# A change to a kernel

A Trainium2 kernel in raw Bass. Each change is traced through the code before it is run; then its result is given, and at the end why.

## The inputs

The reference program's inputs, by name, type and shape:

~~~text
x: float32 [8, 128, 512]
ctx_4096: float32 [8, 128, 512]
pos_BxS2: int32 [8, 128]
mask_BxSxS2_ik0: int32 [8, 128, 128]
mask_1x1xSxS2_ff0: float32 [1, 1, 128, 128]
mask_SxS2_bk0: bool [128, 128]
g_xattn: float32 [4]
g_ffn: float32 [4]
L0_xattn_Wq: float32 [512, 4096]
L0_xattn_Wk: float32 [512, 1024]
L0_xattn_Wv: float32 [512, 1024]
L0_xattn_Wo: float32 [4096, 512]
L0_ffn_base_W: float32 [512, 512]
L0_ffn_gate_W: float32 [28, 512]
L0_ffn_lora_A: float32 [28, 8, 512]
L0_ffn_lora_B: float32 [28, 512, 8]
L1_xattn_q_proj_w: float32 [4096, 512]
L1_xattn_k_proj_w: float32 [1024, 512]
L1_xattn_v_proj_w: float32 [1024, 512]
L1_xattn_o_proj_w: float32 [512, 4096]
L1_xattn_q_norm_w: float32 [128]
L1_xattn_k_norm_w: float32 [128]
L1_ffn_qweight: int32 [512, 512]
L1_ffn_scales: float32 [8192, 1]
L1_ffn_zeros: float32 [8192, 1]
L1_ffn_bias: float32 [512]
L2_xattn_w_q: float32 [512, 512]
L2_xattn_w_k: float32 [128, 512]
L2_xattn_w_v: float32 [128, 512]
L2_xattn_w_out: float32 [512, 512]
L2_ffn_gate_w: float32 [16, 512]
L2_ffn_w_gate_up: float32 [16, 256, 512]
L2_ffn_w_down: float32 [16, 512, 128]
L2_ffn_shared_w_gate_up: float32 [1024, 512]
L2_ffn_shared_w_down: float32 [512, 512]
L3_xattn_Wq: float32 [4096, 512]
L3_xattn_Wk: float32 [1024, 512]
L3_xattn_Wv: float32 [1024, 512]
L3_xattn_Wo: float32 [512, 4096]
L3_xattn_q_norm_w: float32 [128]
L3_xattn_k_norm_w: float32 [128]
L3_ffn_gate_w: float32 [8, 512]
L3_ffn_gate_b: float32 [8]
L3_ffn_expert_w: float32 [8, 512, 512]
L3_ffn_expert_b: float32 [8, 512]
~~~

## The kernel

This version passes the check below. Parts that the changes do not touch are left out, as marked.

~~~python
from collections import defaultdict
from contextlib import ExitStack
import numpy as np
import concourse.bass as bass
from concourse import mybir
F32 = mybir.dt.float32
F32R = mybir.dt.float32r
I32 = mybir.dt.int32
U8 = mybir.dt.uint8
BF16 = mybir.dt.bfloat16
ALU = mybir.AluOpType
ACT = mybir.ActivationFunctionType
AX = mybir.AxisListType.X
P = 128
NB = 8
T = NB * P
D = 512
CH = D // P
G = 8
R = 4
HG = R * P
# ... lines 22 to 29 left out
E2, SHARED_TILES = 16, 4
E3 = 8
TOP2 = 2
TILES2 = TOP2 * T // P + E2 - 1
TILES3 = T // P + E3 - 1
CLEAR = 512
BATCHES = ((0, 6), (6, NB))
# ... lines 37 to 41 left out
LO_ROW = 32
HL = E0 * RANK
# ... lines 44 to 49 left out
SCALE = float(P) ** -0.5
BLOCK = 32
BLOCKS = P // BLOCK
# ... lines 53 to 58 stand in the diff
        self.sem, self.by, self.made, self.numbers, self.counting = sem, by, 0, {}, True
    def of(self, key):
        return self.sem, self.by * (self.numbers.get(key, 0) if self.counting else self.numbers[key])
    def now(self, key):
        self.made += 1
        if self.counting:
            self.numbers[key] = self.made
        assert self.numbers[key] == self.made, key
        return self.sem, self.by
# ... lines 68 to 73 left out
class Schedule:
# ... lines 75 to 77 left out
        self.plan, self.landing, self.asked = [], [], 0
# ... lines 79 to 81 left out
        self.order = []
        self.first, self.units, self.five, self.tables = {}, {}, {}, {}
# ... lines 84 to 88 left out
    def at(self, i, order, name, *args, needs=(), frees=()):
        self.events[i].append((order, len(self.events[i]), name, args, needs, frees))
    def need(self, rows, i, order, kind="float"):
        numbers = [self.asked + m for m in range(len(rows))]
        self.asked += len(rows)
        self.plan.extend((i, order, n, half, kind, row) for n, row in zip(numbers, rows)
                         for half in range(2 if kind in ("float", "quantised") else 1))
        return numbers
    def norm(self, i, stage, b, late=False):
# ... lines 98 to 109 left out
    def attention(self, layer, first, base):
        lag = 6
        units = [(g, b) for g in range(G) for b in range(NB)]
        self.first[layer], self.units[layer] = first, units
        for u, (g, b) in enumerate(units):
# ... lines 115 to 124 left out
                    needs=[five[2], self.ctx[b]])
            self.at(i, 45 if ahead else 70, "project", layer, u, needs=five[0:2],
# ... lines 127 to 150 stand in the diff
    def small_heads(self, first, base):
        self.first[2] = first
# ... lines 153 to 190 left out
        low = self.need([base], done_at[0] + 1, 72)
# ... lines 192 to 212 left out
        first = done_at[-1] + 3
# ... lines 214 to 264 left out
    def ffn3(self, done_at, _):
# ... lines 266 to 274 left out
        first = done_at[-1] + 2
# ... lines 276 to 282 left out
        for j in range(EXTRA3):
            self.at(first + max(0, j - 2), 12, "fetch_weights3", j)
# ... lines 285 to 291 stand in the diff
            if s % 2 == 0:
                if KINDS[layer] == "plain":
# ... lines 294 to 314 left out
        self.plan.sort(key=lambda x: x[:4])
# ... lines 316 to 343 left out
        item = self.landing[0]
# ... lines 345 to 362 left out
    def run(self):
        one = {*self.ctx.values(), self.routers}
        self.fetch(-1)
        for n, order in enumerate((13, 14, 17, 18, 20, 21, 22)):
# ... lines 367 to 372 left out
            self.at(2 + n, 8, "late_constants", n)
        self.at(3, 71.5, "make_constants")
# ... lines 375 to 381 stand in the diff
                    now, engine = args
# ... lines 383 to 406 left out
def build(nc, io, out, sublayers=8):
    with ExitStack() as ctx:
        def sb(name, shape, dt=F32):
            return ctx.enter_context(nc.sbuf_tensor(name, shape, dt))
        def pb(name, width):
            return ctx.enter_context(nc.psum_tensor(name, [P, width], F32))
        signals = []
        def signal(name, by=1):
            signals.append(Signal(ctx.enter_context(nc.semaphore(name)), by))
            return signals[-1]
        plan = Schedule(sublayers)
        X = sb("X", [P, NB, XW])
        qk = sb("qk", [P, (R + 1) * P])
        sq = sb("sq", [P, (R + 1) * P])
        qT = [sb(f"qT_{k}", [P, HG], F32R) for k in "hl"]
# ... lines 422 to 428 stand in the diff
        pT = [sb(f"pT_{k}", [P, HG], F32R) for k in "hl"]
        oT = [sb(f"oT_{k}", [P, HG], F32R) for k in "hl"]
        tables = sb("tables", [P, NB, P])
        mask13 = sb("mask13", [P, P])
        mask2u = sb("mask2u", [P, P], U8)
# ... lines 434 to 447 stand in the diff
        pw = sb("pw", [P, 8])
# ... lines 449 to 453 left out
        nmx = sb("nmx", [P, 4, R])
# ... lines 455 to 458 left out
        with ExitStack() as until_last_layer:
            def early(name, shape, dt):
                return until_last_layer.enter_context(nc.sbuf_tensor(name, shape, dt))
# ... lines 462 to 469 left out
                mask0 = until_small_heads.enter_context(nc.sbuf_tensor("mask0", [P, NB, P], BF16))
# ... lines 471 to 477 left out
        before, ones = (mid[:, k * P:(k + 1) * P] for k in range(2, 4))
# ... lines 479 to 482 left out
        def f32(ap):
            return ap.bitcast(F32)
        def cols(n, width=P):
            return slice(n * width, (n + 1) * width)
# ... lines 487 to 531 left out
        kbd2 = [ring_slot(slot) for slot, _, _ in plan.lent[0:2]]
# ... lines 533 to 535 left out
        probs2 = [m[:, k, :] for m in (W, S) for k in range(2)]
        slots_x = nc.dram_tensor("slots_x", (E2 * T, XW), F32).ap()
# ... lines 538 to 557 stand in the diff
            signal(n) for n in ("ln_turned", "low", "low_turned", "ffn0", "ffn1", "logits", "gate_up", "down"))
        expanded = signal("expanded")
        ranked, counted, rows_turned, tile_done = (
            signal(n) for n in ("ranked", "counted", "rows_turned", "tile_done"))
        pv2 = signal("pv2")
# ... lines 563 to 569 stand in the diff
        den_summed2 = signal("den_summed2")
        const, stat, normed_x, xnT_lo, dequant, v_lo, summed, normed, roped_v, qT_lo, kT_lo = (
# ... lines 572 to 579 left out
        onehot_made, slot_made, tabled = (signal(n) for n in ("onehot", "slot", "tabled"))
        blocks_made, p_split = signal("blocks"), signal("p_split")
# ... lines 582 to 588 stand in the diff
        cleared, dispatch_in = signal("cleared", 16), signal("dispatch_in", 16)
        y_stored = [signal(f"y_stored{k}", 16) for k in range(2)]
        scattered = [signal(f"scattered{b}", 16) for b in range(4)]
        consts2_in = [signal(f"consts2_in{k}", 16) for k in range(2)]
        rows_in = [signal(f"rows_in{k}", 16) for k in range(4)]
        weight_in = [signal(f"weight_in{k}", 16) for k in range(4)]
        scales_in, cols_in = signal("scales_in", 16), signal("cols_in", 16)
        x_in = [signal(f"x_in{b}", 16) for b in range(NB)]
        small = {n: signal(f"{n}_in", 16) for n in ("ident", "g_xattn", "g_ffn", "pos", "mask0", "mask13", "mask2", "norm_w0",
                                                    "norm_w1", "norm_w2", "norm_w3", "groupmask", "gate_b", "rev", "bias")}
        def unit(layer, u):
            g, b = plan.units[layer][u]
            at = plan.first[layer] + u
            return KINDS[layer], g, b, at % 2, at % VSLOTS
# ... lines 603 to 610 left out
        def per_head(ap):
            return ap.rearrange("p (r k) -> p r k", r=R)
        def blocks_first(ap):
            return ap.rearrange("p (j h q) -> p h j q", j=BLOCKS, q=BLOCK)
        def by_block(ap):
            return ap.rearrange("p (i r q) -> p r i q", i=BLOCKS, q=BLOCK)
        def heads_first(ap):
            return ap.rearrange("p (r i q) -> p r i q", i=BLOCKS, q=BLOCK)
        def turned_keys(ap):
# ... lines 620 to 630 stand in the diff
            n, half, row = item["piece"], item["half"], item["row"]
# ... lines 632 to 680 left out
        def tensor_program(pe):
# ... lines 682 to 727 left out
            def turn_q(layer, u):
                kind, g, b, k, vs = unit(layer, u)
# ... lines 730 to 733 left out
                bank, name = key_bank(layer, u)
                bank_free(name)
# ... lines 736 to 742 stand in the diff
                    pe.matmul(B_s[:, cols(r, 2 * P)], qT[0][:, cols(r)], kT_both[:, :], start=True, stop=False)
                    t = pe.matmul(B_s[:, cols(2 * r)], qT[1][:, cols(r)], kT[0], start=False, stop=True)
                t.then_inc(*scored.now((layer, u)))
                read["sc"] = read["kT"] = sc_read.of((layer, u))
            def turn_p(layer, u):
# ... lines 748 to 1007 left out
        def scalar_program(act):
            v_reader, sq_reader, W_reader, S_reader, qT_reader, oT_reader, pT_reader, spare_reader = {}, [], {}, {}, [], [], [], []
            def copy(dst, src, scale=1.0):
                return act.activation(dst, src, ACT.Copy, scale=scale)
            def load_x(b):
                act.dma_start(X[:, b, 0:D], io["x"][b]).then_inc(*x_in[b].now(0))
            def load_small(name, dst, src):
                act.dma_start(dst, src).then_inc(*small[name].now(0))
            def rows(vec):
                return vec.partition_broadcast(P)
            def prologue():
# ... lines 1019 to 1021 left out
                load_small("mask0", S[:, :, :].rearrange("p s n -> p (s n)").bitcast(I32), io["mask0"])
            def late_constants(part):
# ... lines 1024 to 1030 stand in the diff
                    load_small("mask13", mask13[:, :], io["mask13"])
                else:
# ... lines 1033 to 1048 left out
            def split(i):
                item = plan.items[i]
                if item["kind"] == "quantised":
# ... lines 1052 to 1057 stand in the diff
                copy(halves(item)[0], landing_place(item)).then_inc(*piece_hi.now(i))
            def project(layer, u):
                kind, g, b, k, vs = unit(layer, u)
                act.wait_ge(*qkv.of((layer, u)))
# ... lines 1062 to 1072 left out
            def turn_q(layer, u):
                act.wait_ge(*qk_turned.of((layer, u)))
                for sem, value in qT_reader:
                    act.wait_ge(sem, value)
# ... lines 1077 to 1091 stand in the diff
                    act.wait_ge(*qk_turned.of(b - 1))
                else:
# ... lines 1094 to 1099 stand in the diff
                    act.wait_ge(*ffn1_done.of(NB - 1))
                if b > 1:
                    act.wait_ge(*v_group2.of((b - 2, G - 1)))
                copy(vall2[b % 2][0], B_qkv[:, HG + P:HG + 2 * P]).then_inc(*v_hi.now(b))
# ... lines 1104 to 1125 left out
            def turn_p2(c):
# ... lines 1127 to 1130 left out
                elif c % 2 == 0 and plan.lent[2 + p][1]:
                    by, key = plan.lent[2 + p][1]
# ... lines 1133 to 1135 left out
            def copy_o2(b):
                act.wait_ge(*pv2.of((4 * b + 3, 1)))
                for sem, value in oT_reader:
                    act.wait_ge(sem, value)
                copy(oT[0][:, :], B_oT[:, :]).then_inc(*oT_hi.now(b))
# ... lines 1141 to 1164 stand in the diff
                    W_reader[k] = [p_turned.of((layer, u))]
# ... lines 1166 to 1168 left out
            def turn_p(layer, u):
# ... lines 1170 to 1187 left out
            def low(b, part):
                if part == 0:
# ... lines 1190 to 1192 left out
                    copy(hs[:, b % 2, :], B_pt[:, 0:HL]).then_inc(*low_copied.now(b))
                if part == 5:
                    act.wait_ge(*low_gap.of(b))
# ... lines 1196 to 1201 stand in the diff
                spare_reader[:] = [ffn0_done.of(b)]
            def route2(b):
                act.wait_ge(*logits.of(("ffn2", b)))
# ... lines 1205 to 1266 left out
            def turn3(t):
# ... lines 1268 to 1270 left out
                elif t == 0:
                    act.wait_ge(*logits.of(("ffn3", NB - 1)))
                copy(xT3[t % 4], turn_banks3[t % 2][0][:, :]).then_inc(*rows_hi.now(t))
# ... lines 1274 to 1286 stand in the diff
                if route.made:
                    dve.wait_ge(route.sem, route.made)
            def stepped(ins):
                ins.then_inc(*route.now(route.made))
            def fill_mask0():
                dve.wait_ge(*small["mask0"].of(0))
                dve.tensor_scalar(mask0[:, :, :], S[:, :, :].rearrange("p s (b k) -> p (s b) k", k=P).bitcast(I32), 0.0,
                                  HIDE, ALU.is_equal, ALU.mult).then_inc(*const.now("mask0"))
# ... lines 1295 to 1301 stand in the diff
                dve.tensor_tensor(bias[:, :].rearrange("p (a n) -> p a n", n=P), same, same, ALU.subtract
                                  ).then_inc(*const.now("bias_zero"))
                dve.wait_ge(*small["bias"].of(0))
# ... lines 1305 to 1307 left out
                lo = bias[LO_ROW:LO_ROW + E3 + 1, :]
                sub(lo, biases[LO_ROW:, :], f32(lo)).then_inc(*const.now("bias_lo"))
            def ln_stats(stage, b):
# ... lines 1311 to 1321 left out
            def ln_apply(stage, b):
                _, mean, scale = mean_and_rstd(stage, b)
# ... lines 1324 to 1329 stand in the diff
                if stage == "ffn3":
                    return
# ... lines 1332 to 1335 left out
            def split(i):
# ... lines 1337 to 1350 left out
            def project(layer, u):
# ... lines 1352 to 1366 left out
                elif kind == "rope":
# ... lines 1368 to 1371 left out
                    if u < NB:
                        dve.wait_ge(*rope_in[b].of(0))
                    if u:
                        dve.wait_ge(*roped.of((layer, u - 1)))
# ... lines 1376 to 1382 stand in the diff
                    sub(lo, B_unit[:, HG + P:HG + 2 * P], f32(hi)).then_inc(*v_lo.now((layer, u)))
            def normalise(layer, u):
                kind, g, b, k, vs = unit(layer, u)
# ... lines 1386 to 1392 stand in the diff
                                  unit_bank(layer, u)[0][:, 0:HG + P].rearrange("p (h d) -> p h d", d=P),
                                  rn[:, k, 0:R + 1].unsqueeze(2).to_broadcast([P, R + 1, P]), ALU.mult
                                  ).then_inc(*normed.now((layer, u)))
            def fill_tables():
                dve.wait_ge(*small["mask2"].of(0))
                dve.wait_ge(*small["ident"].of(0))
                dve.tensor_copy(ident_r, ident[:, :])
                dve.tensor_scalar(mask2, mask2u[:, :], -1.0, -HIDE, ALU.add, ALU.mult).then_inc(*mask2_made.now(0))
# ... lines 1401 to 1420 stand in the diff
                dve.tensor_reduce(nmx[:, k, :], S3, AX, ALU.max, negate=True).then_inc(*maxed.now((layer, u)))
# ... lines 1422 to 1425 left out
            def turn_p(layer, u):
                dve.wait_ge(*pT_hi.of((layer, u)))
                sub(pT[1][:, :], B_pt[:, :], f32(pT[0][:, :])).then_inc(*pT_lo.now((layer, u)))
            def blocks_p(layer, u):
# ... lines 1430 to 1538 left out
            def ffn0(b):
                dve.wait_ge(*ffn0_done.of(b))
                add_to_x(b, ffn0_bank(b)[0], gates[:, 4:5], ("ffn0", b))
            def fill_pick():
# ... lines 1543 to 1548 stand in the diff
                add_to_x(b, B_qkv[:, 0:D], gates[:, 5:6], ("ffn1", b))
            def choose2(batch, part):
# ... lines 1551 to 1555 left out
                order = rev[:, 0:E2].unsqueeze(1).to_broadcast([P, n, E2])
# ... lines 1557 to 1601 left out
                dve.tensor_copy(slot2_i[:, :, at], slot2[:, :, at]).then_inc(*slot_made.now(("ffn2", batch)))
# ... lines 1603 to 1666 left out
                dve.tensor_tensor(per_row2[2], other, top, ALU.subtract).then_inc(*route_max.now("ffn2"))
# ... lines 1668 to 1674 left out
                dve.tensor_tensor(per_row2[8], per_row2[7], per_row2[3], ALU.mult).then_inc(*comb_made.now("ffn2"))
# ... lines 1676 to 1822 left out
                dve.tensor_scalar(hi, expert3[1][rows, :], lane3[rows, :], None, ALU.is_equal).then_inc(*tabled.now("hi"))
# ... lines 1824 to 1846 left out
            parts = {"fill_mask0": fill_mask0, "make_constants": make_constants, "copy_qkv2": project2, "turn_q2": turn_q2,
# ... lines 1848 to 1854 stand in the diff
                     "collect2": collect2, "up": up,
# ... lines 1856 to 1860 left out
        def pool_program(pool):
# ... lines 1862 to 1884 left out
            def project(layer, u):
# ... lines 1886 to 1895 left out
                elif kind == "rope":
# ... lines 1897 to 1899 left out
                    pool.wait_ge(*roped_v.of((layer, u)))
# ... lines 1901 to 1919 stand in the diff
                    pool.wait_ge(*small["groupmask"].of(0))
                if b > 1:
                    pool.wait_ge(*scored.of(2 * R * (b - 2) + 2 * R - 1))
                elif plan.lent[b][1]:
                    by, key = plan.lent[b][1]
# ... lines 1925 to 2017 left out
            def fetch_weights3(j):
# ... lines 2019 to 2025 left out
                sem = (*weight_in, rope_in[ROWS3])[j % 5]
# ... lines 2027 to 2029 left out
            def tile3(t):
                pool.wait_ge(*row_out.of(t))
                if t:
                    pool.wait_ge(*rope_in[(t - 1) % ROWS3].of(("out", t - 1)))
                row = rows3[t % ROWS3]
                pool.indirect_dma_start(out=out_rows, in_=row[:, 0:D], in_offset=None,
# ... lines 2036 to 2042 stand in the diff
            for name, args in plan.order:
                if name in parts:
                    parts[name](*args)
        def sync_program(sync):
# ... lines 2047 to 2075 left out
            def store_p(layer, u):
# ... lines 2077 to 2080 left out
                sync.dma_start(between_p[k].rearrange("(p n) -> p n", p=P), S[:, k, :]).then_inc(*p_stored[k].now((layer, u)))
            def load_p(layer, u):
                k = unit(layer, u)[3]
# ... lines 2084 to 2089 stand in the diff
                sync.dma_start(tables[:, :, :], io["groupcols"].partition_broadcast(P)).then_inc(*cols_in.now(0))
            def clear_slots(n):
                sync.dma_start(slots_x[n * CLEAR:(n + 1) * CLEAR, :], io["zero"]).then_inc(*cleared.now(n))
# ... lines 2093 to 2106 left out
            def fill_dispatch3():
                sync.wait_ge(*x_add.of(("ffn2", NB - 1, TOP2 - 1)))
                sync.dma_start(dispatch[:, 0:DISPATCH3], io["dispatch3"]).then_inc(*dispatch_in.now(0))
# ... lines 2110 to 2122 stand in the diff
        norm_order = [args for name, args in plan.order if name == "ln_apply"]
        ln_place = {args: n % 2 for n, args in enumerate(norm_order)}
# ... lines 2125 to 2136 left out
    return w.reshape(CH, P, -1).transpose(1, 0, 2)
def _two(w):
# ... lines 2139 to 2144 stand in the diff
    return full
def _two_rows(w):
# ... lines 2147 to 2158 left out
def _layout(i):
    pieces = _big(i["L0_xattn_Wq"], i["L0_xattn_Wk"], i["L0_xattn_Wv"], i["L0_xattn_Wo"])
    low = np.concatenate([i["L0_ffn_lora_A"].reshape(HL, D).T, i["L0_ffn_gate_W"].T], axis=1)
# ... lines 2162 to 2191 left out
        along(number)], axis=1)
# ... lines 2193 to 2198 left out
    return {
# ... lines 2200 to 2213 left out
        "g_ffn": i["g_ffn"],
        "pos": i["pos_BxS2"].T,
# ... lines 2216 to 2223 stand in the diff
        "ident": np.eye(P, dtype=np.float32),
        "groupmask": (groups[:, None] == np.arange(G)[None, :]).astype(np.float32),
# ... lines 2226 to 2233 left out
    io = {n[3:]: nc.dram_tensor(n, a.shape, mybir.dt.from_np(a.dtype), kind="ExternalInput").ap() for n, a in arrays.items()}
# ... lines 2235 to 2239 left out
~~~

## The check

Each version is built for the chip and then run in the instruction-level simulator with its race detector on. The run must end, and the outputs must be finite and agree with the reference within bounds. A version can fail by a data race, a semaphore race, a deadlock, NaN or inf, wrong values, a read of memory that it has not written, or a refusal by the build. The simulator fills memory that was never written with NaN and refuses most reads of bytes that still belong to an earlier tile.

## Change 1, to the kernel above

~~~diff
--- before.py
+++ after.py
@@ -53,6 +53,8 @@
 KINDS = ("rope", "norm", "plain", "norm")
 ASIDE = (0, 1), (0, 3), (3, 1)
 AHEAD = tuple((0, u) for u in range(1, 5))
+TURNED_BY_DMA = {(layer, u) for layer in (0, 1, 3) for u in range(NB, G * NB - 4)}
+LAST_BY_DMA = G * NB - 5
 TURNED_BY_PE = {*((0, u) for u in range(4)), *((3, u) for u in range(G * NB - 4, G * NB))}
 class Signal:
     def __init__(self, sem, by=1):
@@ -127,24 +129,39 @@
                     frees=[(n, "qkv", (layer, u), i + 0.7) for n in five[0:3]] if last else ())
             if KINDS[layer] == "norm":
                 self.at(i + 1, 6 if layer == 1 and u < NB else 10, "normalise", layer, u)
-            self.at(i + 1, 50, "turn_q", layer, u)
-            self.at(i + 1, 50, "split_k", layer, u)
-            self.at(i + 2, 40, "scores", layer, u)
-            self.at(i + 2, 41, "low_scores", layer, u)
-            self.at(i + 2, 56, "mask", layer, u)
-            self.at(i + 2, 71, "exp", layer, u)
-            self.at(i + 3, 9, "probs", layer, u)
-            if (layer, u) in TURNED_BY_PE:
-                self.at(i + lag - 2, 46 if u == 0 and (layer, 1) in AHEAD else 30, "turn_p", layer, u)
+            if (layer, u) in TURNED_BY_DMA:
+                self.at(i + 1, 10.2 if KINDS[layer] == "norm" else 11, "blocks_q", layer, u)
+                self.at(i + 1, 12, "store_q", layer, u)
+                self.at(i + 1, 72, "load_q", layer, u)
+                self.at(i + 2, 13, "split_k", layer, u)
+                self.at(i + 2, 13.5, "split_q", layer, u)
+                self.at(i + 2, 70.5, "scores", layer, u)
+                self.at(i + 3, 4, "mask", layer, u)
+                self.at(i + 3, 16, "exp", layer, u)
+                self.at(i + 3, 40, "probs", layer, u)
+                self.at(i + 3, 42, "blocks_p", layer, u)
+                self.at(i + 3, 42, "store_p", layer, u)
+                self.at(i + 3, 73, "load_p", layer, u)
+                self.at(i + 4, 45, "split_p", layer, u)
             else:
-                self.at(i + 3, 21, "blocks_p", layer, u)
-                self.at(i + 3, 21, "store_p", layer, u)
-                self.at(i + 3, 62, "load_p", layer, u)
-                self.at(i + lag - 2, 60, "split_p", layer, u)
+                self.at(i + 1, 72 if (layer, u - 1) in TURNED_BY_DMA else 50, "turn_q", layer, u)
+                self.at(i + 1, 72 if (layer, u - 1) in TURNED_BY_DMA else 50, "split_k", layer, u)
+                self.at(i + 2, 40, "scores", layer, u)
+                self.at(i + 2, 56, "mask", layer, u)
+                self.at(i + 2, 71, "exp", layer, u)
+                self.at(i + 3, 9, "probs", layer, u)
+                if (layer, u) in TURNED_BY_PE:
+                    self.at(i + lag - 2, 46 if u == 0 and (layer, 1) in AHEAD else 30, "turn_p", layer, u)
+                else:
+                    self.at(i + 3, 21, "blocks_p", layer, u)
+                    self.at(i + 3, 21, "store_p", layer, u)
+                    self.at(i + 3, 62, "load_p", layer, u)
+                    self.at(i + lag - 2, 60, "split_p", layer, u)
             self.at(i + lag - 1, 20, "times_v", layer, u)
             self.at(i + lag, 0, "attn_out", layer, u, needs=five[3:5],
                     frees=[(n, "attn_out", (layer, u), i + lag) for n in five[3:5]] if last else ())
-            self.at(i + lag, 10.5 if KINDS[layer] == "norm" else 0, "add_out", layer, u)
+            self.at(i + lag, 10.5 if KINDS[layer] == "norm" or i + lag - 1 - first in range(NB, LAST_BY_DMA + 1) else 0,
+                    "add_out", layer, u)
             if NB <= u < len(units) - NB:
                 self.steady.add(i)
         return [first + units.index((G - 1, b)) + lag for b in range(NB)]
@@ -285,7 +302,7 @@
         return done_at
     def lay_out(self, sublayers):
         self.ctx = {b: self.need([b], 1 + b, 70.5 if b else 69, "ctx")[0] for b in range(NB)}
-        self.routers = self.need([0], 40, 0, "routers")[0]
+        self.routers = self.need([0], 2 * G * NB + 10, 0, "routers")[0]
         first, row, done_at = 1, 0, [0] * NB
         for s in range(sublayers):
             layer = s // 2
@@ -375,7 +392,7 @@
         self.at(5, 74, "make_gates")
         for i in range(1, end + 1):
             for order in ((71, 90) if i < 7 else (15, 90) if i in self.steady else (5, 24, 46, 90)):
-                self.at(i, order, "next", i + order / 100, "dve" if order in (15, 46) else "pool")
+                self.at(i, order, "next", i + order / 100, "dve" if order == 46 else "pool")
         for i in range(end + 1):
             for _, _, name, args, needs, frees in sorted(self.events[i], key=lambda x: x[:2]):
                 if name == "next":
@@ -422,7 +439,10 @@
         kT_both = sb("kT", [P, 2 * P], F32R)
         kT = [kT_both[:, k * P:(k + 1) * P] for k in range(2)]
         v = [sb(f"v_{k}", [P, VSLOTS, P], F32R) for k in "hl"]
+        with ExitStack() as inner_units:
+            q_in = inner_units.enter_context(nc.sbuf_tensor("q_in", [P, BLOCKS, (R + 1) * BLOCK], F32))
         spare = [sb(f"spare_{k}", [P, 2 * P], F32R) for k in "hl"]
+        routers = [sb(f"routers_{k}", [P, CH * E2], F32R) for k in "hl"]
         hsT = [m[0:HL // 2, :] for m in spare]
         S = sb("S", [P, 2, HG])
         W = sb("W", [P, 2, HG])
@@ -434,14 +454,13 @@
         ident = sb("ident", [P, P])
         xn = sb("xn", [P, 2, XW])
         raw = sb("raw", [P, RAWS, HALF])
-        routers = [sb(f"routers_{k}", [P, CH * E2], F32R) for k in "hl"]
         bias = sb("bias", [P, D], F32R)
         pick1 = spare[1][:, P:2 * P]
         gates = sb("gates", [P, 8])
         comb = sb("comb", [P, NB, E2])
         pos = sb("pos", [P, NB], I32)
-        norm_w = sb("norm_w", [P, 4])
-        wqk = sb("wqk", [P, 2])
+        norm_w = sb("norm_w", [P, 8])
+        wqk = sb("wqk", [P, 4])
         groupmask = sb("groupmask", [P, G])
         gate_b = sb("gate_b", [P, E3])
         rev = sb("rev", [P, E0])
@@ -538,20 +557,27 @@
         out_rows = out.rearrange("b p d -> (b p) d")
         slots_y = nc.dram_tensor("slots_y", (TILES2 * P, D), F32).ap()
         between_p = [nc.dram_tensor(f"between_p{k}", (P * HG,), F32).ap() for k in range(2)]
+        between_q = [nc.dram_tensor(f"between_q{k}", (P * (HG + P),), F32).ap() for k in range(2)]
         scales = [tables[:, :, :].rearrange("p a n -> p (a n)")[:, h * HALF:(h + 1) * HALF] for h in range(2)]
         B_qkv = pb("B_qkv", 1024)
-        B_qT = pb("B_qT", 512)[:, :]
         B_s = pb("B_s", 1024)
         B_sc, B_kT = B_s[:, 0:512], B_s[:, 512:1024]
-        B_more = pb("B_more", 1024)
-        B_pt, B_oT = B_more[:, 0:512], B_more[:, 512:1024]
+        B_three = pb("B_three", 1536)
+        B_qT, B_pt, B_oT = (B_three[:, k * 512:(k + 1) * 512] for k in range(3))
+        B_more, B_other = B_three[:, 512:1536], B_three[:, 0:1024]
         def unit_bank(layer, u):
-            return (B_more, ("pt", "oT")) if (layer, u) in ASIDE else (B_qkv, ("qkv",))
+            if (layer, u) in ASIDE:
+                return B_more, ("pt", "oT")
+            return (B_other, ("qT", "pt")) if u % 2 and NB <= u < G * NB - NB else (B_qkv, ("qkv",))
         B_out = pb("B_out", 512)
         def probs_split(layer, u):
             return (pT_lo if (layer, u) in TURNED_BY_PE else p_split).of((layer, u))
         def key_bank(layer, u):
             return (B_pt[:, 0:P], "pt") if NB <= u < G * NB - 2 else (B_out[:, 0:P], "out")
+        def qk_read(layer, u):
+            return (q_blocks if (layer, u) in TURNED_BY_DMA else qk_turned).of((layer, u))
+        def q_split(layer, u):
+            return (q_low if (layer, u) in TURNED_BY_DMA else qT_lo).of((layer, u))
         qkv, qk_turned, scored, p_turned, pv, attn_out = (
             signal(n) for n in ("qkv", "qk_turned", "scored", "p_turned", "pv", "attn_out"))
         ln_turned, low_done, low_turned, ffn0_done, ffn1_done, logits, gate_up, down_done = (
@@ -563,7 +589,8 @@
         tanhed, xnT_hi, piece_hi, v_hi, qk_copied, squared, qT_hi, kT_hi, exped, pT_hi, oT_hi = (
             signal(n) for n in ("tanhed", "xnT_hi", "piece_hi", "v_hi", "qk_copied", "squared", "qT_hi", "kT_hi", "exped",
                                 "pT_hi", "oT_hi"))
-        rows_hi, low_scored = signal("rows_hi"), signal("low_scored")
+        rows_hi, q_blocks, q_low, low_masked, k_scaled = (signal(n) for n in ("rows_hi", "q_blocks", "q_low", "low_masked", "k_scaled"))
+        q_stored, q_loaded = ([signal(f"{n}{k}", 16) for k in range(2)] for n in ("q_stored", "q_loaded"))
         y_copied = {"act": signal("y_copied_act"), "dve": signal("y_copied_dve")}
         low_copied, gap_exp, route_exp, hsT_hi, tanh2, act_hi = (
             signal(n) for n in ("low_copied", "gap_exp", "route_exp", "hsT_hi", "tanh2", "act_hi"))
@@ -582,7 +609,7 @@
         p_stored, p_loaded = ([signal(f"{n}{k}", 16) for k in range(2)] for n in ("p_stored", "p_loaded"))
         variance, rstd_done, mean_square, rms, roped, probs, pw_made = (
             signal(n) for n in ("variance", "rstd", "mean_square", "rms", "roped", "probs", "pw"))
-        kbd_made2, v_group2, masked = signal("kbd2"), signal("v_group2"), signal("masked")
+        kbd_made2, v_group2 = signal("kbd2"), signal("v_group2")
         piece_lo = {"dve": signal("piece_lo_dve"), "pool": signal("piece_lo_pool")}
         rope_in = [signal(f"rope{b}", 16) for b in range(NB)]
         landed = [signal(f"landed{k}", 16) for k in range(RAWS)]
@@ -620,11 +647,14 @@
             return ap.rearrange("p (a j) -> p j a", j=BLOCKS)
         def block_keys(ap):
             return ap.rearrange("p (j a) -> p j a", j=BLOCKS)
-        def key_columns(layer, u):
-            bank = key_bank(layer, u)[0]
-            return bank if (layer, u) in TURNED_BY_PE else turned_keys(bank)
-        def key_rows(layer, u, ap):
-            return ap if (layer, u) in TURNED_BY_PE else block_keys(ap)
+        def key_weights(layer, u):
+            which = layer - 1 + ((layer, u) in TURNED_BY_DMA)
+            return wqk[:, which:which + 1]
+        queries_in = q_in[:, :, 0:R * BLOCK].rearrange("p i (r q) -> p r i q", q=BLOCK)
+        keys_in = q_in[:, :, cols(R, BLOCK)].rearrange("p i (a j) -> p j i a", j=BLOCKS)
+        q_turns = xn[:, :, :].rearrange("p a n -> p (a n)")[:, 0:HG + P]
+        def keys_by_part(ap):
+            return ap.rearrange("p (j i a) -> p j i a", j=BLOCKS, i=BLOCKS)
         score_parts = B_s[:, :].rearrange("p (r a k) -> p r a k", r=R, a=2)
         out_bank2 = B_qkv[:, 0:D]
         def halves(item):
@@ -736,7 +766,7 @@
                 pe.transpose(bank, qk[:, cols(R)], ident[:, :]).then_inc(*qk_turned.now((layer, u)))
                 read["qT"], read[name] = qT_lo.of((layer, u)), kT_lo.of((layer, u))
             def scores(layer, u):
-                pe.wait_ge(*qT_lo.of((layer, u)))
+                pe.wait_ge(*q_split(layer, u))
                 pe.wait_ge(*kT_lo.of((layer, u)))
                 bank_free("sc", "kT")
                 for r in range(R):
@@ -1024,7 +1054,7 @@
                 if part == 0:
                     load_small("bias", W[0:LO_ROW + E3 + 1, 0, :], io["bias"])
                     for n in range(4):
-                        load_small(f"norm_w{n}", norm_w[:, n:n + 1], io["norm_w"][n])
+                        load_small(f"norm_w{n}", norm_w[:, 2 * n:2 * n + 2], io["norm_w"][n])
                 elif part == 1:
                     load_small("g_xattn", gates[:, 0:4], rows(io["g_xattn"]))
                     load_small("g_ffn", gates[:, 4:8], rows(io["g_ffn"]))
@@ -1052,6 +1082,9 @@
                     act.wait_ge(*dequant.of(("scale", i)))
                 else:
                     act.wait_ge(*landed[item["raws"][0]].of(i))
+                if item["kind"] == "routers":
+                    act.wait_ge(*q_low.of((1, LAST_BY_DMA)))
+                    act.wait_ge(*kT_lo.of((1, LAST_BY_DMA)))
                 if item["half"] == 0 and item["kind"] in ("float", "quantised") and item["freed"]:
                     by, key = item["freed"]
                     act.wait_ge(*freed_by[by].of(key))
@@ -1077,15 +1110,27 @@
                 copy(qT[0][:, :], B_qT).then_inc(*qT_hi.now((layer, u)))
             def split_k(layer, u):
                 kind = KINDS[layer]
-                act.wait_ge(*qk_turned.of((layer, u)))
+                by_dma = (layer, u) in TURNED_BY_DMA
+                act.wait_ge(*(q_loaded[unit(layer, u)[3]] if by_dma else qk_turned).of((layer, u)))
                 for sem, value in qT_reader:
                     act.wait_ge(sem, value)
                 if layer == 3 and u == 0:
                     act.wait_ge(*kbd_made2.of(NB - 1))
-                scale = wqk[:, layer // 2:layer // 2 + 1] if kind == "norm" else 1.0
+                scale = key_weights(layer, u) if kind == "norm" else 1.0
                 if kind == "norm" and u == 0:
                     act.wait_ge(*const.of("wqk"))
-                copy(key_rows(layer, u, kT[0]), key_columns(layer, u), scale).then_inc(*kT_hi.now((layer, u)))
+                if by_dma:
+                    if kind == "norm":
+                        copy(keys_in, keys_in, scale).then_inc(*k_scaled.now((layer, u)))
+                        act.wait_ge(*k_scaled.of((layer, u)))
+                    copy(keys_by_part(kT[0]), keys_in).then_inc(*kT_hi.now((layer, u)))
+                else:
+                    copy(block_keys(kT[0]), turned_keys(key_bank(layer, u)[0]), scale).then_inc(*kT_hi.now((layer, u)))
+            def split_q(layer, u):
+                act.wait_ge(*q_loaded[unit(layer, u)[3]].of((layer, u)))
+                for sem, value in qT_reader:
+                    act.wait_ge(sem, value)
+                copy(heads_first(qT[0][:, :]), queries_in).then_inc(*qT_hi.now((layer, u)))
             def project2(b):
                 act.wait_ge(*qkv.of(b))
                 if b:
@@ -1094,6 +1139,8 @@
                     act.wait_ge(*qk_turned.of((1, len(plan.units[1]) - 1)))
                 copy(qk[:, :], B_qkv[:, 0:HG + P]).then_inc(*qk_copied.now(b))
                 if b == 0:
+                    act.wait_ge(*q_low.of((1, LAST_BY_DMA)))
+                    act.wait_ge(*kT_lo.of((1, LAST_BY_DMA)))
                     for sem, value in spare_reader:
                         act.wait_ge(sem, value)
                 if b == 1:
@@ -1141,24 +1188,16 @@
                 oT_reader[:] = [attn_out.of(b)]
             def scores(layer, u):
                 qT_reader[:] = [scored.of((layer, u))]
-            def low_scores(layer, u):
-                k = unit(layer, u)[3]
-                act.wait_ge(*scored.of((layer, u)))
-                if layer == 0 and u == 0:
-                    act.wait_ge(*const.of("mask0"))
-                if layer == 3 and u < 2:
-                    for t in range(TILES2 - 2, TILES2):
-                        act.wait_ge(*y_stored[t % 2].of((2, t)))
-                elif k in S_reader:
-                    act.wait_ge(*S_reader[k])
-                copy(per_head(S[:, k, :]), score_parts[:, :, 1, :], SCALE).then_inc(*low_scored.now((layer, u)))
             def exp(layer, u):
                 kind, g, b, k, vs = unit(layer, u)
                 act.wait_ge(*maxed.of((layer, u)))
                 for token in W_reader.get(k, ()):
                     act.wait_ge(*token)
                 for r in range(R):
-                    t = act.activation(W[:, k, cols(r)], S[:, k, cols(r)], ACT.Exp, bias=nmx[:, k, r:r + 1],
+                    probs_r, scores_r = W[:, k, cols(r)], S[:, k, cols(r)]
+                    if (layer, u) in TURNED_BY_PE:
+                        probs_r, scores_r = turned_keys(probs_r), block_keys(scores_r)
+                    t = act.activation(probs_r, scores_r, ACT.Exp, bias=nmx[:, k, r:r + 1],
                                        accum_out=den[:, k, r:r + 1])
                 t.then_inc(*exped.now((layer, u)))
                 if (layer, u) in TURNED_BY_PE:
@@ -1196,6 +1235,9 @@
                     act.activation(r1[:, 3:4], r1[:, 2:3], ACT.Exp).then_inc(*gap_exp.now(b))
             def turn_low(b):
                 act.wait_ge(*low_turned.of(b))
+                if b == 0:
+                    act.wait_ge(*q_low.of((0, LAST_BY_DMA)))
+                    act.wait_ge(*kT_lo.of((0, LAST_BY_DMA)))
                 for sem, value in spare_reader:
                     act.wait_ge(sem, value)
                 copy(hsT[0], B_kT[0:HH, 0:2 * P]).then_inc(*hsT_hi.now(b))
@@ -1274,13 +1316,14 @@
             prologue()
             parts = {"copy_qkv2": project2, "turn_q2": turn_q2, "exp2": exp2, "turn_p2": turn_p2, "oT2": copy_o2,
                      "load_x": load_x, "late_constants": late_constants, "make_gates": make_gates, "make_constants": make_constants, "ln_turn": ln_turn,
-                     "split": split, "project": project, "turn_q": turn_q, "split_k": split_k, "scores": scores, "low_scores": low_scores, "exp": exp, "turn_p": turn_p, "split_p": split_p, "times_v": times_v, "low": low,
+                     "split": split, "project": project, "turn_q": turn_q, "split_k": split_k, "split_q": split_q, "scores": scores, "exp": exp, "turn_p": turn_p, "split_p": split_p, "times_v": times_v, "low": low,
                      "turn_low": turn_low, "route2": route2, "weigh2": weigh2, "turn2": turn2, "load_rows2": load_rows2, "expand2": expand2,
                      "turn_act2": turn_act2, "contract2": contract2, "up": up, "turn3": turn3}
             for name, args in plan.order:
                 if name in parts:
                     parts[name](*args)
         def vector_program(dve):
+            S_reader = {}
             def sub(dst, a, b):
                 return dve.tensor_tensor(dst, a, b, ALU.subtract)
             def then():
@@ -1295,7 +1338,7 @@
             def make_constants():
                 for n in range(4):
                     dve.wait_ge(*small[f"norm_w{n}"].of(0))
-                dve.tensor_tensor(wqk[:, :], norm_w[:, 0:2], norm_w[:, 2:4], ALU.mult).then_inc(*const.now("wqk"))
+                dve.tensor_tensor(wqk[:, :], norm_w[:, 0:4], norm_w[:, 4:8], ALU.mult).then_inc(*const.now("wqk"))
                 biases = W[0:LO_ROW + E3 + 1, 0, :]
                 dve.wait_ge(*small["ident"].of(0))
                 same = ident[:, :].unsqueeze(1).to_broadcast([P, D // P, P])
@@ -1324,6 +1367,9 @@
                 dve.wait_ge(*rstd_done.of((stage, b)))
                 if ln_turned.numbers and normed_x.made > 1:
                     dve.wait_ge(ln_turned.sem, normed_x.made - 1)
+                if stage in ("ffn0", "ffn1", "ffn3") and b < 2:
+                    layer = int(stage[3:])
+                    dve.wait_ge(*q_stored[unit(layer, LAST_BY_DMA)[3]].of((layer, LAST_BY_DMA)))
                 dve.tensor_scalar(normed_rows(stage, b), X[:, b, 0:D], mean, scale, ALU.subtract, ALU.mult
                                   ).then_inc(*normed_x.now((stage, b)))
             def ln_turn(stage, b):
@@ -1376,7 +1422,7 @@
                     dve.tensor_tensor(sq3.rearrange("p h (a d) -> p h a d", a=2), bank.rearrange("p h (a d) -> p h a d", a=2),
                                       cos, ALU.mult)
                     if u:
-                        dve.wait_ge(*qk_turned.of((layer, u - 1)))
+                        dve.wait_ge(*qk_read(layer, u - 1))
                     dve.tensor_tensor(qk3[:, :, 0:half], bank[:, :, half:P], sin, ALU.mult)
                     dve.tensor_tensor(qk3[:, :, half:P], bank[:, :, 0:half], sin, ALU.mult).then_inc(*roped_v.now((layer, u)))
                     dve.wait_ge(*roped_v.of((layer, u)))
@@ -1386,7 +1432,7 @@
                 dve.wait_ge(*rms.of((layer, u)))
                 dve.wait_ge(*v_lo.of((layer, u)))
                 if u or layer == 1:
-                    dve.wait_ge(*qk_turned.of((layer, u - 1) if u else (0, len(plan.units[0]) - 1)))
+                    dve.wait_ge(*(qk_read(layer, u - 1) if u else qk_read(0, len(plan.units[0]) - 1)))
                 else:
                     dve.wait_ge(*rows_turned.of((2, TILES2 - 1)))
                 dve.tensor_tensor(qk[:, :].rearrange("p (h d) -> p h d", d=P),
@@ -1401,20 +1447,45 @@
             def turn_q(layer, u):
                 dve.wait_ge(*qT_hi.of((layer, u)))
                 sub(qT[1][:, :], B_qT, f32(qT[0][:, :])).then_inc(*qT_lo.now((layer, u)))
+            def blocks_q(layer, u):
+                k = unit(layer, u)[3]
+                dve.wait_ge(*{"rope": roped, "norm": normed}[KINDS[layer]].of((layer, u)))
+                if u == NB:
+                    dve.wait_ge(*ln_turned.of((f"attn{layer}", NB - 1)))
+                else:
+                    dve.wait_ge(*q_stored[1 - k].of((layer, u - 1)))
+                dve.transpose(blocks_first(q_turns), qk[:, :].rearrange("p (h j q) -> p h j q", j=BLOCKS, q=BLOCK)
+                              ).then_inc(*q_blocks.now((layer, u)))
             def split_k(layer, u):
-                kind, g, b, k, vs = unit(layer, u)
-                bank = key_columns(layer, u)
-                hi, lo = (key_rows(layer, u, m) for m in kT)
+                kind = KINDS[layer]
+                if (layer, u) in TURNED_BY_DMA:
+                    turned, (hi, lo) = keys_in, (keys_by_part(m) for m in kT)
+                else:
+                    turned, (hi, lo) = turned_keys(key_bank(layer, u)[0]), (block_keys(m) for m in kT)
                 dve.wait_ge(*kT_hi.of((layer, u)))
-                if kind == "rope":
-                    sub(lo, bank, f32(hi)).then_inc(*kT_lo.now((layer, u)))
+                if kind == "rope" or (layer, u) in TURNED_BY_DMA:
+                    sub(lo, turned, f32(hi)).then_inc(*kT_lo.now((layer, u)))
                 else:
-                    dve.scalar_tensor_tensor(out=lo, in0=bank, scalar=wqk[:, layer // 2:layer // 2 + 1], in1=f32(hi),
+                    dve.scalar_tensor_tensor(out=lo, in0=turned, scalar=key_weights(layer, u), in1=f32(hi),
                                              op0=ALU.mult, op1=ALU.subtract).then_inc(*kT_lo.now((layer, u)))
             def mask(layer, u):
-                k = unit(layer, u)[3]
+                kind, g, b, k, vs = unit(layer, u)
                 S3 = per_head(S[:, k, :])
-                dve.wait_ge(*masked.of((layer, u)))
+                m = mask0[:, b, :] if kind == "rope" else mask13[:, :]
+                dve.wait_ge(*scored.of((layer, u)))
+                if layer == 0 and u == 0:
+                    dve.wait_ge(*const.of("mask0"))
+                if layer == 1 and u == 0:
+                    dve.wait_ge(*small["mask13"].of(0))
+                if layer == 3 and u < 2:
+                    for t in range(TILES2 - 2, TILES2):
+                        dve.wait_ge(*y_stored[t % 2].of((2, t)))
+                elif k in S_reader:
+                    dve.wait_ge(*S_reader[k])
+                S_reader[k] = (exped if (layer, u) in TURNED_BY_PE else p_stored[k]).of((layer, u))
+                dve.scalar_tensor_tensor(out=S3, in0=score_parts[:, :, 1, :], scalar=SCALE, in1=m.unsqueeze(1).to_broadcast([P, R, P]),
+                                         op0=ALU.mult, op1=ALU.add).then_inc(*low_masked.now((layer, u)))
+                dve.wait_ge(*low_masked.of((layer, u)))
                 dve.scalar_tensor_tensor(out=S3, in0=score_parts[:, :, 0, :], scalar=SCALE, in1=S3, op0=ALU.mult, op1=ALU.add
                                          ).then_inc(*sc_read.now((layer, u)))
                 dve.wait_ge(*sc_read.of((layer, u)))
@@ -1543,6 +1614,7 @@
                 row, lo_row = (ident[:, c:c + 1].to_broadcast([P, P]) for c in (E3, LO_ROW + E3))
                 dve.wait_ge(*small["ident"].of(0))
                 dve.wait_ge(*ffn0_done.of(NB - 1))
+                dve.wait_ge(*q_low.of((1, LAST_BY_DMA)))
                 dve.tensor_tensor(pick1, row, lo_row, ALU.add).then_inc(*pick_made.now(0))
             def ffn1(b):
                 dve.wait_ge(*ffn1_done.of(b))
@@ -1848,7 +1920,7 @@
                      "max2": max2, "sum2": sum2, "turn_p2": turn_p2,
                      "oT2": copy_o2, "add_out2": project_out2,
                      "ln_stats": ln_stats, "ln_apply": ln_apply, "ln_turn": ln_turn, "split": split, "project": project,
-                     "normalise": normalise, "fill_tables": fill_tables, "turn_q": turn_q, "split_k": split_k, "mask": mask,
+                     "normalise": normalise, "fill_tables": fill_tables, "turn_q": turn_q, "blocks_q": blocks_q, "split_k": split_k, "mask": mask,
                      "probs": denominators, "turn_p": turn_p, "blocks_p": blocks_p, "times_v": times_v, "add_out": output, "low": low,
                      "turn_low": turn_low, "ffn0": ffn0, "fill_pick": fill_pick, "ffn1": ffn1, "choose2": choose2, "both2": both2_made,
                      "slots2": slots2, "table2": table2, "weigh2": weigh2, "apply2": apply2, "expand2": expand2, "contract2": contract2,
@@ -1901,19 +1973,10 @@
                     pool.tensor_tensor(qk3[:, :, 0:half], sq3[:, :, 0:half], qk3[:, :, 0:half], ALU.subtract)
                     pool.tensor_tensor(qk3[:, :, half:P], sq3[:, :, half:P], qk3[:, :, half:P], ALU.add
                                        ).then_inc(*roped.now((layer, u)))
-            def low_scores(layer, u):
-                kind, g, b, k, vs = unit(layer, u)
-                S3 = per_head(S[:, k, :])
-                m = mask0[:, b, :] if kind == "rope" else mask13[:, :]
-                if layer == 1 and u == 0:
-                    pool.wait_ge(*small["mask13"].of(0))
-                pool.wait_ge(*low_scored.of((layer, u)))
-                if (layer, u) in TURNED_BY_PE:
-                    S4 = S[:, k, :].rearrange("p (r a j) -> p r a j", r=R, j=BLOCKS)
-                    by_token = m.rearrange("p (j a) -> p a j", j=BLOCKS).unsqueeze(1).to_broadcast([P, R, BLOCK, BLOCKS])
-                    pool.tensor_tensor(S4, S4, by_token, ALU.add).then_inc(*masked.now((layer, u)))
-                else:
-                    pool.tensor_tensor(S3, S3, m.unsqueeze(1).to_broadcast([P, R, P]), ALU.add).then_inc(*masked.now((layer, u)))
+            def split_q(layer, u):
+                pool.wait_ge(*qT_hi.of((layer, u)))
+                pool.tensor_tensor(heads_first(qT[1][:, :]), queries_in, heads_first(f32(qT[0][:, :])), ALU.subtract
+                                   ).then_inc(*q_low.now((layer, u)))
             def turn_q2(b):
                 pool.wait_ge(*kT_lo.of(b))
                 if b == 0:
@@ -2036,7 +2099,7 @@
                                         out_offset=bass.IndirectOffsetOnAxis(ap=row[:, D + 2:D + 3].bitcast(I32), axis=0)
                                         ).then_inc(*rope_in[t % ROWS3].now(("out", t)))
             prologue()
-            parts = {"rope": rope, "ln_stats": ln_stats, "split": split, "project": project, "low_scores": low_scores, "probs": normalise_p, "split_p": split_p,
+            parts = {"rope": rope, "ln_stats": ln_stats, "split": split, "project": project, "split_q": split_q, "probs": normalise_p, "split_p": split_p,
                      "turn_q2": turn_q2, "group_v2": group_v2, "sum2": sum2, "scatter2": scatter2,
                      "fetch_weights2": fetch_weights2, "fetch_rows2": fetch_rows2, "gather2": gather2, "scatter3": scatter3,
                      "fetch_rows3": fetch_rows3, "fetch_weights3": fetch_weights3, "tile3": tile3}
@@ -2084,6 +2147,25 @@
                 sync.wait_ge(*p_stored[k].of((layer, u)))
                 sync.dma_start(W[:, k, :].rearrange("p (i n) -> p i n", i=BLOCKS),
                                between_p[k].rearrange("(i p n) -> p i n", i=BLOCKS, p=P)).then_inc(*p_loaded[k].now((layer, u)))
+            def store_q(layer, u):
+                k = unit(layer, u)[3]
+                sync.wait_ge(*q_blocks.of((layer, u)))
+                if q_loaded[k].made:
+                    sync.wait_ge(q_loaded[k].sem, q_loaded[k].by * q_loaded[k].made)
+                sync.dma_start(between_q[k].rearrange("(p n) -> p n", p=P), q_turns).then_inc(*q_stored[k].now((layer, u)))
+            def load_q(layer, u):
+                k = unit(layer, u)[3]
+                sync.wait_ge(*q_stored[k].of((layer, u)))
+                if u > NB:
+                    sync.wait_ge(*q_low.of((layer, u - 1)))
+                    sync.wait_ge(*kT_lo.of((layer, u - 1)))
+                elif layer == 1:
+                    sync.wait_ge(*ffn0_done.of(NB - 1))
+                elif layer == 3:
+                    sync.wait_ge(*v_group2.of((NB - 1, G - 1)))
+                    sync.wait_ge(*logits.of(("ffn2", NB - 1)))
+                sync.dma_start(q_in[:, :, :], between_q[k].rearrange("(i p n) -> p i n", i=BLOCKS, p=P)
+                               ).then_inc(*q_loaded[k].now((layer, u)))
             def fill_tables():
                 last = max(i["id"] for i in plan.items if i["kind"] == "quantised")
                 sync.wait_ge(*dequant.of(("scale", last)))
@@ -2110,13 +2192,13 @@
             def load_weights3(e):
                 sync.wait_ge(*qkv.of((3, len(plan.units[3]) - 1)))
                 sync.dma_start(weight3(e), io["experts"][cols(e), :]).then_inc(*x_in[e].now("w"))
-            parts = {"load": load, "store_p": store_p, "load_p": load_p, "fill_tables": fill_tables, "clear_slots": clear_slots,
+            parts = {"load": load, "store_p": store_p, "load_p": load_p, "store_q": store_q, "load_q": load_q, "fill_tables": fill_tables, "clear_slots": clear_slots,
                      "fill_dispatch2": fill_dispatch2, "load_weights2": load_weights2, "contract2": contract2,
                      "fill_dispatch3": fill_dispatch3, "load_weights3": load_weights3}
             for name, args in plan.order:
                 if name in parts:
                     parts[name](*args)
-            for done in (*landed, *p_stored, *p_loaded, scales_in, cols_in, cleared, *consts2_in, dispatch_in, *y_stored, *scattered, *rows_in, *weight_in, *x_in, *small.values(), *rope_in):
+            for done in (*landed, *p_stored, *p_loaded, *q_stored, *q_loaded, scales_in, cols_in, cleared, *consts2_in, dispatch_in, *y_stored, *scattered, *rows_in, *weight_in, *x_in, *small.values(), *rope_in):
                 if done.made:
                     sync.wait_ge(done.sem, done.by * done.made)
         x_last = {}
@@ -2139,6 +2221,8 @@
     return [w[:, 0:2].reshape(P, PIECE), w[:, 2:4].reshape(P, PIECE)]
 def _keys_by_block(mask):
     return np.ascontiguousarray(mask.reshape(*mask.shape[:-1], BLOCK, BLOCKS).swapaxes(-1, -2)).reshape(mask.shape)
+def _dims_by_block(w):
+    return np.stack([w, w.reshape(BLOCKS, BLOCK).T.reshape(P)], axis=1)
 def _pad(w):
     full = np.zeros((P, PIECE), np.float32)
     full[:w.shape[0], :w.shape[1]] = w
@@ -2216,8 +2300,8 @@
         "mask0": _keys_by_block(i["mask_BxSxS2_ik0"].transpose(1, 0, 2)).reshape(P, NB * P),
         "mask13": _keys_by_block(i["mask_1x1xSxS2_ff0"].reshape(P, P)),
         "mask2": i["mask_SxS2_bk0"].view(np.int32),
-        "norm_w": np.stack([i["L1_xattn_q_norm_w"], i["L3_xattn_q_norm_w"], i["L1_xattn_k_norm_w"],
-                            i["L3_xattn_k_norm_w"]])[:, :, None],
+        "norm_w": np.stack([_dims_by_block(i["L1_xattn_q_norm_w"]), _dims_by_block(i["L3_xattn_q_norm_w"]),
+                            _dims_by_block(i["L1_xattn_k_norm_w"]), _dims_by_block(i["L3_xattn_k_norm_w"])]),
         "bias": _two_rows(np.concatenate([i["L3_ffn_expert_b"], i["L1_ffn_bias"][None, :]])),
         "gate_b": i["L3_ffn_gate_b"],
         "rope": np.concatenate([cos, sin], axis=1).astype(np.float32),
~~~

### Trace

1. The hunks, in the diff's order.
   - Unit sets: `TURNED_BY_DMA` (layers 0, 1 and 3, u 8..59) and `LAST_BY_DMA` (59).
   - `attention`: a new event chain for those units. `low_scores` goes, and `add_out` moves to order 10.5 for some units.
   - `routers` is needed at 138 instead of 40. The `next` at order 15 goes to pool.
   - SBUF: `q_in` sits in a stack that closes at once, `routers` moves to just after `spare`, `norm_w` becomes [P,8] and `wqk` [P,4].
   - DRAM `between_q`. PSUM `B_three` holds qT, pt and oT, and odd units use `B_other`.
   - Semaphores q_blocks, q_low, low_masked, k_scaled, q_stored and q_loaded are added. low_scored and masked go.
   - Helpers `key_weights`, `queries_in`, `keys_in`, `q_turns`, `keys_by_part`.
   - PE scores waits `q_split`. Scalar gains `split_q`, guards on routers, project2 and turn_low, and permuted exp for PE-turned units.
   - Vector gains `blocks_q`, a new `mask` and guards in ln_apply and fill_pick. Pool gains `split_q`. Sync gains store_q and load_q. Host weights are stacked by `_dims_by_block`.

2. Does `q_in` overlap other tensors? It is 4·160·4 = 2560 bytes per partition, released before `spare` (2·1024 bytes) and `routers` (2·4·16·4 = 512 bytes) are taken. The sum is 2560, so the overlay is exact if the allocator reuses the hole. Every write of spare or routers must be ordered against q_in.

3. Layer 0. `load_q(0,8)` has no spare wait, and no printed line writes spare before `turn_low`. `turn_low(0)` waits `q_low.of((0, 59))` and `kT_lo.of((0, 59))`. q_low follows qT_hi, and kT_lo follows kT_hi, so all four readers are covered. Closed.

4. Layer 1. `load_q(1,8)` waits `ffn0_done.of(NB - 1)`, after PE's reads of hsT. `fill_pick` writes bytes 1536..2047 and waits only q_low(1,59). Those bytes include key columns 448..479. DVE's own `split_k` waited kT_hi and is earlier on DVE's queue, so Scalar's reads are done, provided fill_pick is traced after that split. Its event is left out. A placement during layer 1 would stop DVE before blocks_q(1,59) and deadlock; nothing printed places it there.

5. Routers. Act's split waits q_low(1,59), which needs Act's own `split_q(1,59)`. Layer 0 starts at 1 and finishes batches at 1+56+b+6 = 63..70. Layer 1's first is left out; any first up to 77 puts split_q at or before slot 138. The date 138 fits, but how early `next` may split an item is in left-out lines. This remains an open deadlock risk, not a finding.

6. Layers 2 and 3. `project2(0)` waits both layer-1 signals before the spare bytes. `load_q(3,8)` waits v_group2(7,7) and logits(ffn2,7), the last vall2 and routers reads as named. pick1 is read by ffn1, and `ffn1_done.of(NB - 1)` is waited in project2. Closed as far as printed.

7. Layout. The DVE transpose works in 32×32 blocks: q_turns partition 32i+a, column (j,h,q) holds token 32i+q, dimension 32j+a. The flat address is (128i+4a+j)·160 + 32h+q. The load `(i p n) -> p i n` gives partition 4a+j, block i. Queries and keys share that order, so the contraction is unchanged.
   - `_dims_by_block` gives w[j,a] at row 4a+j in its second column. wqk's columns 0..3 are L1 natural, L1 blocked, L3 natural, L3 blocked, and `which = layer - 1 + by_dma` picks 0/1 and 2/3. Right.

8. Key order. keys_in takes q = 4a'+j, and kT column (j,i,a') is 32j+8i+a', token 4(8i+a')+j. `block_keys` with `turned_keys` puts token 4A+j at 32j+A. They agree with A = 8i+a', and masks through `_keys_by_block` match. PE-turned units now also use this order, and `exp` writes `turned_keys(probs_r)` from `block_keys(scores_r)`, so W returns to natural order for `turn_p`.

9. q_in in the steady state. For u=9, `load_q` waits q_stored[k](9), then q_low(8) and kT_lo(8). Those come at orders 13.5 and 13 of the same slot as load_q(9) at 72, so the sync queue is not stuck. Scalar's in-place `copy(keys_in, keys_in, scale)` waits k_scaled before the next read.
   - `store_q` waits `q_loaded[k].made` before overwriting DRAM. Each semaphore's second store waits for the first's load, so no other DMA can fill the count.

10. xn. `blocks_q(8)` waits ln_turned(attn, 7); later ones wait q_stored of u-1. ln_apply for ffn0, ffn1 and ffn3, b<2, waits q_stored(layer,59), and 58's store was waited in blocks_q(59). ffn0's first ln_apply depends on slot 63, after store_q(0,59) at slot 61. No cycle.

11. S and score banks. `mask` now does two PSUM reads on DVE: scaled low part plus mask into S, a wait on low_masked, then the high part. Each has one PSUM input, as the Trainium skill's PSUM page demands. The waits of the removed blocks reappear: mask0, mask13, y_stored for layer 3 u<2, and `S_reader` as exped or p_stored of the slot's previous user. sc_read still frees both banks.

12. PSUM `B_other`. Odd u 9..55 write 768 columns over qT and pt. DMA units no longer transpose into B_qT or key_bank. The non-DMA u=7 turns at slot first+8, before u=9's project, and u=60 turns after u=55 is read. PE's waits for these names are left out; `unit_bank` returns the names, as for ASIDE.

13. Scheduling edges. scores(59) stands at first+61, 70.5; turn_q(60) is at first+61, 72, so qT_reader already names scored(59). mask(59) and exp(59) at first+62 (4, 16) precede scores(60) at 40. normalise(u+1) and rope wait `qk_read`, the q_blocks signal if unit u is a DMA unit. The final key `qk_turned.of((1, 63))` exists, since 63 is not in the DMA set.

14. Operand legality. Pool's `split_q` reads and writes SBUF only. Free dims are at most three. Space growth is 24 bytes before padding.

15. No printed line yields a fault. The riskiest new access is `load_q` writing over spare and routers; it is closed by ffn0_done, v_group2 and logits on sync, and by the q_low/kT_lo waits on Scalar. What remains is a deadlock if routers' split or fill_pick is traced before unit (1,59), which unseen lines decide. The forecast is a pass.

Verdict before the run: it passes the check (chance of passing: 69 in 100).

### Result

The version passed the check. It also gave the right result on a Trainium2 chip.

## Why change 1 passed

A near version failed with a data race:

~~~text
RaceCondition: Single-core race (core 0)
WRITE(qT_h) without proper synchronization with prior op READ(qT_h) which is Pool instruction #400, but this WRITE is only synchronized with Pool instructions through #399.
Prior Instruction I-33590 :  PL TensorTensor wait:S[qT_hi]>=60 out=[dt.float32r@qT_l_set:[[512, 128], [1, 512]]] in=[dt.float32@q_in_set:[[640, 128], [32, 4], [160, 4], [1, 32]], dt.float32@qT_h_set:[[512, 128], [1, 512]]] op=AluOpType.subtract  update:S[q_low]++1
[cut]
~~~

From that version to this one:

~~~diff
--- before.py
+++ after.py
@@ -145,6 +145,6 @@
                 self.at(i + 4, 45, "split_p", layer, u)
             else:
-                self.at(i + 1, 50, "turn_q", layer, u)
-                self.at(i + 1, 50, "split_k", layer, u)
+                self.at(i + 1, 72 if (layer, u - 1) in TURNED_BY_DMA else 50, "turn_q", layer, u)
+                self.at(i + 1, 72 if (layer, u - 1) in TURNED_BY_DMA else 50, "split_k", layer, u)
                 self.at(i + 2, 40, "scores", layer, u)
                 self.at(i + 2, 56, "mask", layer, u)
~~~

The weakest point is the return from units in `TURNED_BY_DMA` to units whose queries PE turns, where units 59 and 60 share the `qT` pair. On the Scalar engine `turn_q` waits only for its own unit's `qk_turned` and for what `qT_reader` holds, and the Scalar program's `scores` replaces that list when its event is reached.

DMA units have `scores` at `i + 2`, 70.5, so `scores(0,59)` falls at first+61, 70.5. `turn_q(0,60)` is in the same slot. In the near version its order is 50, so `qT_reader` still names `scored` of unit 58, and no printed wait makes its `copy(qT[0][:, :], B_qT)` follow Pool's read for unit 59.

The message fits: `wait:S[qT_hi]>=60` is unit 59 of layer 0, and the prior instruction is Pool's `split_q`, which reads `qT_h` and raises `q_low`. The message as printed does not name the writer; of the two events that the repair moves, only `turn_q` writes `qT`, so it is `turn_q(0,60)`.

At order 72, the list names `scored(0,59)`. PE's `scores` first waits `q_split`, which is `q_low` for that unit, so that one wait also covers Pool's read. The rule comes from the code (a wait list updated in schedule order) and from the message.

On a chip the early write could spoil unit 59's queries; not run.

The trace in hindsight. The forecast was right. Step 13 decided it: scores(59) at 70.5 and turn_q(60) at 72 of the same slot, "so `qT_reader` already names scored(59)". It did not spell out that `scored` covers Pool's read through `q_low`.

Step 4 is false in "A placement during layer 1 would stop DVE before blocks_q(1,59) and deadlock": a placement in layer 1 after that unit's `split_k` would not stop it. Between `blocks_q(1,59)` (first+60, 10.2) and `split_k(1,58)` (first+60, 13) it still would, since `load_q(1,59)` waits `kT_lo` of unit 58. Step 4's "waits only q_low(1,59)" also passes over the waits of `fill_pick` on `ident` and `ffn0_done`, which do not cover layer 1's reads.

The doubts of steps 4, 5 and 15, an early `fill_pick` or routers split, rested on left-out lines; the pass shows that no such deadlock occurs in this schedule. Step 2's hole reuse was assumed from the 2560-byte sum, and step 12's PE waits are left out. The other recounted numbers hold.

To carry over. When some units of a sequence move to a later schedule order and a wait list is updated in that order, check the first unit after the switch: its overwrite must be traced after the event that records the previous unit's reader, or follow a wait or an explicit drain that covers that reader's read.
